# A change to a kernel

A Trainium2 kernel in raw Bass. Each change is traced through the code before it is run; then its result is given, and at the end why.

## The inputs

The reference program's inputs, by name, type and shape:

~~~text
x: float32 [128, 128, 128]
adj: float32 [128, 128, 128]
nodemask: float32 [128, 128]
L0_gnn_W1: float32 [5, 128, 256]
L0_gnn_b1: float32 [5, 256]
L0_gnn_W2: float32 [5, 256, 128]
L0_gnn_b2: float32 [5, 128]
L0_gnn_fusion_w: float32 [5]
L0_ffn_Wg: float32 [8, 128]
L0_ffn_bg: float32 [8]
L0_ffn_W1: float32 [8, 512, 128]
L0_ffn_b1: float32 [8, 512]
L0_ffn_W2: float32 [8, 128, 512]
L0_ffn_b2: float32 [8, 128]
L1_gnn_W: float32 [128, 128]
L1_gnn_b: float32 [128]
L1_ffn_sW1: float32 [128, 128]
L1_ffn_sb1: float32 [128]
L1_ffn_sW2: float32 [128, 128]
L1_ffn_sb2: float32 [128]
L1_ffn_sW3: float32 [128, 128]
L1_ffn_sb3: float32 [128]
L1_ffn_eW1: float32 [4, 128, 128]
L1_ffn_eb1: float32 [4, 128]
L1_ffn_eW2: float32 [4, 128, 64]
L1_ffn_eb2: float32 [4, 64]
L1_ffn_eW3: float32 [4, 64, 128]
L1_ffn_eb3: float32 [4, 128]
L1_ffn_gW: float32 [128, 4]
L1_ffn_gb: float32 [4]
~~~

## The kernel

This version passes the check below. Parts that the changes do not touch are left out, as marked.

~~~python
import numpy as np
import concourse.bass as bass
from concourse import mybir
from contextlib import ExitStack
F32 = mybir.dt.float32
F16 = mybir.dt.float16
F32R = mybir.dt.float32r
I32 = mybir.dt.int32
ALU = mybir.AluOpType
ACT = mybir.ActivationFunctionType
AX = mybir.AxisListType
P = 128
B = 128
N = P
D = P
R = 4
W = R * P
GROUPS = [list(range(25)), [0, 1, 2, 3, 4, 5, 6, 7, 8], [0, 9, 10, 11, 12, 13, 14], [6, 7, 8, 12, 13, 14],
          [3, 4, 5, 9, 10, 11]]
GN = [len(g) for g in GROUPS]
GPT = [P // n for n in GN]
GB = [-(-(-(-B // k)) // R) for k in GPT]
GOFF = [sum(GN[:g]) for g in range(len(GROUPS))]
GR = sum(GN)
NGB = sum(GB)
GHID = 256
E0 = 8
H0 = 512
HC = H0 // P
TILE = 512
NT = (2 * B * N + E0 * (TILE - 1)) // TILE
NTP = NT + NT % 2
TB = 8
NCOL = NTP * R
WW = HC * P + HC * D
EW = WW + HC + 2
E1 = 4
KV = 97
GWID = GHID + 2 * D + 2 + D
BIG = -3.0e38
# ... lines 41 to 47 left out
    before = (i[:, None] < i[None, :]).astype(np.float32)
# ... lines 49 to 68 left out
CF_W = CF_J + NTP
CH_U, CH_1, CH_I, CH_H = 0, P, 2 * P, 3 * P
CH_W = 3 * P + NCOL
def build(nc, x_tok, x_grp, a_grp, w_grp, fus, wg, bg, w_exp, a_t, w_gcn, b_gcn, mask_t,
          w_s, b_s, e_w1, e_w2, e_w3, b_e, b_out, gw, gb, cf_d, ch_d, sel_d, selp_d, out):
    xln_d = nc.dram_tensor("xln_scratch", (B * N, D), F32, kind="Internal").ap()
    y_d = nc.dram_tensor("expert_rows_scratch", (NTP * TILE, D), F32, kind="Internal").ap()
    c_d = [nc.dram_tensor(f"group_rows_scratch{g}", (GB[g] * R * GPT[g] * GN[g], D), F32, kind="Internal").ap()
           for g in range(len(GROUPS))]
    top = ExitStack()
    with top:
        def alloc(ctx, name, shape, dt=F32):
            return ctx.enter_context(nc.sbuf_tensor(name, shape, dt))
        def bank(ctx, name, shape, dt=F32):
            return ctx.enter_context(nc.psum_tensor(name, shape, dt))
        def sem(name):
            return top.enter_context(nc.semaphore(name))
        def pair(name):
            return [sem(name + "_even"), sem(name + "_odd")]
        def turns(eng, n, body):
            body(0, 0, True, False)
            body(0, 1, True, True)
            with eng.Fori(2, n - 1, 2) as i:
                body(i, 0, True, True)
                body(i, 1, True, True)
            body(n, 0, False, True)
        def turns3(eng, n, body):
            body(0, 0, True, False, False)
            body(0, 1, True, True, False)
            with eng.Fori(2, n - 1, 2) as i:
                body(i, 0, True, True, True)
                body(i, 1, True, True, True)
            body(n, 0, False, True, True)
            body(n, 1, False, False, True)
        def turns4(eng, n, body):
            for j in range(4):
                body(j - j % 2, j % 2, True, j >= 1, j >= 2, j >= 3)
            with eng.Fori(4, n - 1, 2) as i:
                body(i, 0, True, True, True, True)
                body(i, 1, True, True, True, True)
            for j in range(n, n + 3):
                body(j - j % 2, j % 2, False, j < n + 1, j < n + 2, True)
# ... lines 111 to 122 left out
        with ExitStack() as ctx:
# ... lines 124 to 185 left out
            with nc.Block() as block:
# ... lines 187 to 191 left out
                    def load(j):
                        sp.dma_start(xg[j % 2][:, :, :], x_grp[j]).then_inc(loaded[j % 2], 16)
                        sp.dma_start(ar[j % 2][:, :, :], a_grp[j]).then_inc(loaded[j % 2], 16)
                    def store(j):
                        g, b = batch_of[j]
                        rows = GPT[g] * GN[g]
                        dst = c_d[g][b * R * rows:(b + 1) * R * rows, :].rearrange("(k r) d -> r k d", r=rows)
                        sp.wait_ge(orl_ready, j + 1)
                        sp.dma_start(dst, orl[j % 2][0:rows, :, :]).then_inc(stored[j % 2], 16)
# ... lines 201 to 220 left out
                def _(pool):
# ... lines 222 to 224 left out
                    plus = ident.unsqueeze(1).to_broadcast([P, R, P])
                    def body(i, p, first, middle, back):
                        j = i + p
                        if first:
                            pool.wait_ge(loaded[p], 16 * i + 32)
                            if middle:
                                pool.wait_ge(y_done, j)
                            nc.gpsimd.tensor_tensor(ag[p][:, :, :], ar[p][:, :, :], plus, ALU.add)\
# ... lines 233 to 242 left out
                def _(act):
# ... lines 244 to 246 left out
                    nc.scalar.activation(fe[:, :], fe[:, :], ACT.Exp).then_inc(fus_exp, 1)
                    def body(i, p, first, middle, back):
                        j = i + p
                        q = 1 - p
                        if middle:
                            act.wait_ge(t_done, j)
                            nc.scalar.activation(yt[:, :], p_t[:, :, :].rearrange("p r d -> p (r d)"), ACT.Copy)\
# ... lines 254 to 265 left out
                def _(pe):
                    def body(i, p, first, middle, back):
                        j = i + p
                        q = 1 - p
                        if middle:
                            pe.wait_ge(xs_ready, j)
                            for k in range(R):
# ... lines 273 to 283 left out
                        if first:
# ... lines 285 to 288 left out
                            last.then_inc(deg_done, 1)
                        if middle:
                            pe.wait_ge(ys_ready, j)
                            for k in range(R):
                                last = nc.tensor.transpose(p_t[:, k, :], ys[:, k, :], ident)
                            last.then_inc(t_done, 1)
                        if back:
# ... lines 296 to 301 left out
                            last.then_inc(o_done, 1)
                        if middle:
                            pe.wait_ge(w_loaded[q], 8 * i + 16 if p else 8 * i)
                            pe.wait_ge(yt_ready, j)
# ... lines 306 to 312 left out
                def _(dve):
# ... lines 314 to 330 left out
                    dve.sem_inc(os_ready, 1)
                    def body(i, p, first, middle, back):
                        j = i + p
                        q = 1 - p
                        if first:
# ... lines 336 to 338 left out
                            last.then_inc(stat_s, 1)
                        if middle:
                            dve.wait_ge(y_done, j)
                            nc.vector.tensor_tensor(ys[:, :, :], p_y[:, :, :],
# ... lines 343 to 357 left out
                        if first:
# ... lines 359 to 364 left out
                            nc.vector.tensor_scalar(nz[p][:, :], nz[p][:, :], -1.0, 1.0, ALU.mult, ALU.add)\
                              .then_inc(dinv_s, 1)
                        if middle:
                            dve.wait_ge(w_loaded[q], 8 * i + 16 if p else 8 * i)
                            if back:
# ... lines 370 to 400 left out
        with ExitStack() as ctx:
            RG = 2 * R
            NB = B // RG
# ... lines 404 to 424 left out
            root_done = sem("r_root_done")
            nb_ready = sem("r_nb_ready")
            xl_ready = sem("r_xl_ready")
            t_done = sem("r_t_done")
# ... lines 429 to 432 left out
            with nc.Block() as block:
                @block.sync
                def _(sp):
                    def load(j, p):
                        for g in range(len(GROUPS)):
                            src = c_d[g][0:B * GN[g], :].rearrange("(b n) d -> n b d", n=GN[g])
                            sp.dma_start(ct[p][GOFF[g]:GOFF[g] + GN[g], :, :], src[:, bass.ds(RG * j, RG), :])\
                              .then_inc(loaded[p], 16)
                    def store(j, p):
                        sp.wait_ge(xl_ready, 2 * j + 2)
                        sp.dma_start(xln_d.rearrange("(b n) d -> n b d", n=N)[:, bass.ds(RG * j, RG), :],
                                     xl[p][:, :, :]).then_inc(stored[p], 16)
# ... lines 445 to 459 left out
                def _(pool):
                    def roots(j, p):
                        pool.wait_ge(pre_ready, j + 1)
                        nc.gpsimd.tensor_tensor(root[p][:, :], pre[p][:, :], mhalf[:, 0:RG], ALU.pow)\
                          .then_inc(root_done, 1)
                    roots(0, 0)
                    roots(1, 1)
                    with pool.Fori(2, NB - 1, 2) as i:
                        for p in range(2):
                            pool.wait_ge(xl_ready, 2 * (i + p) - 2)
                            roots(i + p, p)
                @block.scalar
                def _(act):
                    def body(i, p, first, second, third, last_):
                        j = i + p
                        if third:
                            act.wait_ge(stored[p], 8 * i - 15)
                            act.wait_ge(nb_ready, j - 1)
                            act.sem_inc(passed, 1)
                            for k in range(RG):
# ... lines 480 to 521 left out
                def _(dve):
# ... lines 523 to 526 left out
                    def body(i, p, first, second, third, last_):
# ... lines 528 to 530 left out
                        if third:
                            dve.wait_ge(root_done, j - 1)
                            nc.vector.scalar_tensor_tensor(nb[p][:, :], mv[p][:, :, 0], -1.0, root[p][:, :],
                                                           ALU.mult, ALU.mult).then_inc(nb_ready, 1)
                        if second:
                            rows = xtok[:, bass.ds(RG * b, RG), :]
# ... lines 537 to 612 left out
                def _(pool):
                    nc.gpsimd.memset(zero[:, :], 0.0).then_inc(zero_set, 1)
                @block.sync
                def _(sp):
                    sp.dma_start(wall[:, :, :], w_exp).then_inc(w_loaded, 16)
                    sp.wait_ge(w_loaded, 16)
# ... lines 619 to 626 left out
                    def times_node(m, p):
                        act.wait_ge(hot_s, m + 1)
                        for k in range(2):
                            last = nc.scalar.activation(lp[p][k][:, :, :], hot[k][:, :, :], ACT.Copy,
                                                        scale=cf[:, CF_P:CF_P + 1])
                        last.then_inc(lp_ready, 1)
# ... lines 633 to 674 left out
                    def step(ins):
                        count[0] += 1
                        ins.then_inc(s, 1)
                        dve.wait_ge(s, count[0])
# ... lines 679 to 739 left out
                        def column(k):
                            nc.vector.tensor_tensor(hh[p][k][:, :, :], iota_c[:, :, :],
                                                    hi_h[:, k, tiles].unsqueeze(1).to_broadcast([P, NCOL, TB]),
                                                    ALU.is_equal)
# ... lines 744 to 784 left out
        NC = 13
# ... lines 786 to 839 left out
                    def gather(j, p):
                        nc.gpsimd.tensor_copy(idx[p][:, :], ids[:, bass.ds(j * R, R)]).then_inc(idx_ready, 1)
                        pool.wait_ge(idx_ready, j + 1)
                        pool.sem_inc(passed, 1)
                        for k in range(R):
                            pool.indirect_dma_start(
                                out=xg[p][:, k, :], out_offset=None, in_=xln_d,
                                in_offset=bass.IndirectOffsetOnAxis(ap=idx[p][:, k:k + 1], axis=0))\
                                .then_inc(gathered[p], 16)
# ... lines 849 to 856 left out
                    def evacuate(j, p):
                        act.wait_ge(x_done, j + 1)
                        nc.scalar.activation(xh[p][:, :], p_x[:, :, :].rearrange("p r d -> p (r d)"), ACT.Copy)\
                          .then_inc(xh_ready, 1)
                    def hidden(j, p, c):
                        act.wait_ge(h_done, HC * j + c + 1)
                        act.wait_ge(hl_ready, HC * j + c + 1)
                        nc.scalar.activation(hr[c % 2][:, :], p_h[c][:, :], ACT.Relu, bias=bc[p][:, c:c + 1])\
                          .then_inc(hr_ready, 1)
                        act.wait_ge(hr_ready, HC * j + c + 1)
                        nc.scalar.activation(hh[:, c, :], hr[c % 2][:, :], ACT.Copy).then_inc(hh_ready, 1)
                    def turned(j, i, p):
                        act.wait_ge(yo_done, j + 1)
                        act.wait_ge(stored[p], 8 * i + 1)
                        nc.scalar.activation(yo[p][:, :, :], p_yo[:, :, :], ACT.Copy).then_inc(yo_ready, 1)
                    def turn(i, p, after, before):
                        j = i + p
                        hidden(j, p, 0)
                        hidden(j, p, 1)
                        if after:
                            evacuate(j + 1, 1 - p)
                        hidden(j, p, 2)
                        if before:
                            turned(j - 1, i if p else i - 2, 1 - p)
                        hidden(j, p, 3)
# ... lines 882 to 892 left out
                    def transpose_x(j, p, half):
                        pe.wait_ge(gathered[p], half * 16 * R + 16 * R)
                        for k in range(R):
                            last = nc.tensor.transpose(p_x[:, k, :], xg[p][:, k, :], ident)
                        last.then_inc(x_done, 1)
                    def parts(dst, w_hi, w_lo, a_hi, a_lo, start, stop):
                        nc.tensor.matmul(dst, w_hi, a_hi, start=start, stop=False)
                        nc.tensor.matmul(dst, w_hi, a_lo, start=False, stop=False)
                        return nc.tensor.matmul(dst, w_lo, a_hi, start=False, stop=stop)
                    def up(j, p, c):
                        parts(p_h[c][:, :], wh[p][:, cols1(c)], wl[p][:, cols1(c)], xh[p][:, :], xl[p][:, :],
                              True, True).then_inc(h_done, 1)
                    def down(j, p, c):
                        pe.wait_ge(hl_ready, HC * j + c + 3)
                        last = parts(p_y[p][:, :], wh[p][:, cols2(c)], wl[p][:, cols2(c)], hh[:, c, :], hl[:, c, :],
                                     c == 0, c == HC - 1)
                        if c == HC - 1:
                            last.then_inc(y_done, 1)
                    def transpose_y(j, p):
                        pe.wait_ge(yt_ready, j + 1)
                        if not (isinstance(j, int) and j == 0):
                            pe.wait_ge(yo_ready, j)
                        for k in range(R):
                            last = nc.tensor.transpose(p_yo[:, k, :], yt[p][:, k * P:(k + 1) * P], ident)
                        last.then_inc(yo_done, 1)
# ... lines 918 to 959 left out
                    def take(j, p, w, half, ready):
                        cols = slice(half * H0, (half + 1) * H0)
                        nc.vector.tensor_copy(wh[p][:, cols], w[:, cols]).then_inc(wh_ready, 1)
                        dve.wait_ge(wh_ready, 2 * j + half + 1)
                        nc.vector.tensor_tensor(wl[p][:, cols], w[:, cols], wh[p][:, cols].bitcast(F32),
                                                ALU.subtract).then_inc(ready, 1)
                    def of_tile(j):
                        e = dve.value_load(texp[0:1, bass.ds(j, 1)], min_val=0, max_val=E0 - 1)
                        return wall[:, bass.ds(e, 1), :].rearrange("p a w -> p (a w)")
                    def take_1(j, p, w):
                        nc.vector.tensor_copy(bc[p][:, :], w[:, WW:EW])
                        take(j, p, w, 0, w1_ready)
                    def x_lo(j, p):
                        dve.wait_ge(xh_ready, j + 1)
                        nc.vector.tensor_tensor(xl[p][:, :], p_x[:, :, :].rearrange("p r d -> p (r d)"),
                                                xh[p][:, :].bitcast(F32), ALU.subtract).then_inc(xl_ready, 1)
                    def h_lo(j, c):
                        dve.wait_ge(hh_ready, HC * j + c + 1)
                        nc.vector.tensor_tensor(hl[:, c, :], hr[c % 2][:, :], hh[:, c, :].bitcast(F32), ALU.subtract)\
                          .then_inc(hl_ready, 1)
                    def rows(j, p):
                        dve.wait_ge(y_done, j + 1)
                        nc.vector.tensor_scalar(yt[p][:, :], p_y[p][:, :], bc[p][:, HC:HC + 1], None,
                                                ALU.add).then_inc(yt_ready, 1)
# ... lines 984 to 989 left out
                        if before:
                            rows(j - 1, q)
                        if after and before:
                            dve.wait_ge(yt_ready, j)
                            take_1(j + 1, q, w)
                        h_lo(j, 1)
                        if after:
                            x_lo(j + 1, q)
                        h_lo(j, 2)
                        if after and before:
                            take(j + 1, q, w, 1, w2_ready)
                        h_lo(j, 3)
                    for t in range(2):
                        w = of_tile(t)
                        take_1(t, t, w)
                        take(t, t, w, 1, w2_ready)
                    x_lo(0, 0)
                    turn(0, 0, True, False)
                    turn(0, 1, True, True)
                    with dve.Fori(2, NTP - 3, 2) as i:
                        turn(i, 0, True, True)
                        turn(i, 1, True, True)
                    turn(NTP - 2, 0, True, True)
                    turn(NTP - 2, 1, False, True)
                    rows(NTP - 1, 1)
        with ExitStack() as ctx:
            NB = B // R
            vout = alloc(ctx, "vout", [KV, R, D], F32R)
            selp = alloc(ctx, "selp", [2 * R * E1, R, 2, P], F32R)
            ones = alloc(ctx, "ones_l", [P, 1])
            at = [alloc(ctx, f"at{p}", [P, R, P]) for p in range(2)]
            yg = [alloc(ctx, f"yg{p}", [P, 2, R, D]) for p in range(2)]
            idx = [alloc(ctx, f"idx{p}", [P, 2, R], I32) for p in range(2)]
            st = [alloc(ctx, f"st_l{k}", [P, R, 6]) for k in range(2)]
            mv = [alloc(ctx, f"mv_l{k}", [P, R, 2]) for k in range(2)]
            pre = [alloc(ctx, f"pre_l{k}", [P, 2 * R]) for k in range(2)]
            root = [alloc(ctx, f"root_l{k}", [P, 2 * R]) for k in range(2)]
            rd = alloc(ctx, "rd", [P, R])
            nb = [alloc(ctx, f"nb{k}", [P, R]) for k in range(2)]
            dm = alloc(ctx, "dm", [P, R])
            xn = [alloc(ctx, f"xn{k}", [P, R, D]) for k in range(2)]
            x3t = alloc(ctx, "x3t", [P, W])
            x4t = alloc(ctx, "x4t", [P, W])
            gg = alloc(ctx, "gg", [P, R, D])
            gr = alloc(ctx, "gr", [P, R, D])
            hs = [alloc(ctx, f"hs{k}", [P, W]) for k in range(2)]
            he = [alloc(ctx, f"he{e}", [P, W]) for e in range(E1)]
            rp = [alloc(ctx, f"rp{k}", [P, W]) for k in range(2)]
            rc = [alloc(ctx, f"rc{k}", [P, W]) for k in range(2)]
            cw = alloc(ctx, "cw", [P, R, E1])
            cws = alloc(ctx, "cws", [P, P // (R * E1), R, E1], F32R)
            cwt = alloc(ctx, "cwt", [KV, P], F32R)
            outx = [alloc(ctx, f"outx{p}", [P, R, D]) for p in range(2)]
            sm = [alloc(ctx, f"sm{k}", [P, R, E1]) for k in range(6)]
            sv = [alloc(ctx, f"sv{k}", [P, R]) for k in range(8)]
            p_h = [bank(ctx, f"p_lh{k}", [P, W]) for k in range(2)]
            p_t = bank(ctx, "p_lt", [P, R, D])
            p_hl = bank(ctx, "p_hl", [P, R, D])
            p_ag = bank(ctx, "p_ag", [P, R, D])
            p_sm = bank(ctx, "p_sm", [P, 512])
            p_cb = bank(ctx, "p_cb", [P, R, D])
            p_out = bank(ctx, "p_out", [P, R, D])
            LG, CT = 16, P
            flat = lambda t: t[:, :, :].rearrange("p r d -> p (r d)")
            set_ = sem("l_set")
            v_s = sem("l_v_s")
            cw_s = sem("l_cw_s")
            a_loaded = pair("l_a_loaded")
            gathered = pair("l_gathered")
            idx_ready = sem("l_idx_ready")
            a_ready = sem("l_a_ready")
            x2_ready = sem("l_x2_ready")
            deg_done = sem("l_deg_done")
            pre_ready = [sem(f"l_pre_ready{k}") for k in range(2)]
            root_done = [sem(f"l_root_done{k}") for k in range(2)]
            nb_ready = [sem(f"l_nb_ready{k}") for k in range(2)]
            ln = [sem(f"l_norm_steps{k}") for k in range(2)]
            x3_ready = sem("l_x3_ready")
            rd_ready = sem("l_rd_ready")
            weigh = sem("l_weigh_steps")
            sx = sem("l_router_steps")
            xn_ready = [sem(f"l_xn_ready{k}") for k in range(2)]
            t3_done = sem("l_t3_done")
            t4_done = sem("l_t4_done")
            x3t_ready = sem("l_x3t_ready")
            x4t_ready = sem("l_x4t_ready")
            hl_done = sem("l_hl_done")
            gg_ready = sem("l_gg_ready")
            ag_done = sem("l_ag_done")
            gr_ready = sem("l_gr_ready")
            lg_done = sem("l_lg_done")
            d_ready = sem("l_d_ready")
            exp_done = sem("l_exp_done")
            cw_ready = sem("l_cw_ready")
            ct_done = sem("l_ct_done")
            cwt_ready = sem("l_cwt_ready")
            cb_done = sem("l_cb_done")
            h_done = sem("l_h_done")
            h_ready = sem("l_h_ready")
            rc_ready = sem("l_rc_ready")
            out_done = sem("l_out_done")
            out_ready = sem("l_out_ready")
            stored = pair("l_stored")
            SX = 17
            with nc.Block() as block:
                @block.sync
                def _(sp):
                    def load(j, p):
                        sp.dma_start(at[p][:, :, :], a_t[:, bass.ds(R * j, R), :]).then_inc(a_loaded[p], 16)
                    def store(j, p):
                        sp.wait_ge(out_ready, j + 2)
                        sp.dma_start(out.rearrange("b n d -> n b d")[:, bass.ds(R * j, R), :], outx[p][:, :, :])\
                          .then_inc(stored[p], 16)
                    load(0, 0)
                    load(1, 1)
                    for j in range(2, 4):
                        sp.wait_ge(ag_done, j - 1)
                        load(j, j % 2)
                    with sp.Fori(0, NB - 5, 2) as i:
                        for p in range(2):
                            sp.wait_ge(ag_done, i + p + 3)
                            load(i + p + 4, p)
                            store(i + p, p)
                    for j in range(NB - 4, NB):
                        store(j, j % 2)
                    for p in range(2):
                        sp.wait_ge(stored[p], 8 * NB + 1)
                @block.gpsimd
                def _(pool):
                    def gather(j, p):
                        nc.gpsimd.tensor_copy(idx[p][:, :, :], pos_i[:, :, bass.ds(R * j, R)]).then_inc(idx_ready, 1)
                        pool.wait_ge(idx_ready, j + 1)
                        pool.sem_inc(passed, 1)
                        for c in range(2):
                            for k in range(R):
                                pool.indirect_dma_start(
                                    out=yg[p][:, c, k, :], out_offset=None, in_=y_d,
                                    in_offset=bass.IndirectOffsetOnAxis(ap=idx[p][:, c, k:k + 1], axis=0))\
                                    .then_inc(gathered[p], 16)
                    def plus_one(j, p, n):
                        pool.wait_ge(a_loaded[p], n)
                        nc.gpsimd.tensor_tensor(at[p][:, :, :], at[p][:, :, :],
                                                ident.unsqueeze(1).to_broadcast([P, R, P]), ALU.add)\
                          .then_inc(a_ready, 1)
                    def roots(n, k):
                        pool.wait_ge(pre_ready[k], n)
                        w = (2 - k) * R
                        nc.gpsimd.tensor_tensor(root[k][:, 0:w], pre[k][:, 0:w], mhalf[:, 0:w], ALU.pow)\
                          .then_inc(root_done[k], 1)
                    gather(0, 0)
                    plus_one(0, 0, 16)
                    gather(1, 1)
                    plus_one(1, 1, 16)
                    roots(1, 0)
                    pool.wait_ge(x2_ready, 2)
                    gather(2, 0)
                    with pool.Fori(1, NB - 4, 2) as i:
                        for p in range(2):
                            j = i + p
                            plus_one(j + 1, p, 8 * i + 24)
                            roots(j, 1)
                            roots(j + 1, 0)
                            pool.wait_ge(x2_ready, 2 * j + 2)
                            gather(j + 2, 1 - p)
                    plus_one(NB - 2, 0, 8 * NB)
                    roots(NB - 3, 1)
                    roots(NB - 2, 0)
                    pool.wait_ge(x2_ready, 2 * (NB - 3) + 2)
                    gather(NB - 1, 1)
                    plus_one(NB - 1, 1, 8 * NB)
                    for j in (NB - 2, NB - 1):
                        roots(j, 1)
                        roots(j + 1, 0)
                    roots(NB, 1)
                @block.scalar
                def _(act):
                    act.sem_inc(stored[0], 1)
                    act.sem_inc(stored[1], 1)
                    act.wait_ge(set_, 2)
                    def relu(c, u, dst, bias):
                        act.wait_ge(h_done, 8 * c + u + 1)
                        nc.scalar.activation(dst, p_h[u % 2][:, :], ACT.Relu, bias=bias).then_inc(h_ready, 1)
                    def normalise(j, k, scale):
                        act.wait_ge(nb_ready[k], j + 1)
                        act.sem_inc(passed, 1)
                        for r in range(R):
                            last = nc.scalar.activation(
                                xn[k][:, r, :], xtok[:, bass.ds(R * j + r, 1), :].rearrange("p a d -> p (a d)"),
                                ACT.Identity, scale=scale[:, r:r + 1], bias=nb[k][:, r:r + 1])
                        last.then_inc(xn_ready[k], 1)
                    def body(i, p, first, middle, back, final):
                        j = i + p
                        if back:
                            act.wait_ge(t4_done, j - 1)
                            nc.scalar.activation(x4t[:, :], flat(p_ag), ACT.Copy).then_inc(x4t_ready, 1)
                        if final:
                            act.wait_ge(ct_done, j - 2)
                            nc.scalar.activation(cwt[0:3 * R * E1, :], p_sm[0:3 * R * E1, CT:CT + P], ACT.Copy)\
                              .then_inc(cwt_ready, 1)
                        if middle:
                            act.wait_ge(t3_done, j)
                            nc.scalar.activation(x3t[:, :], flat(p_t), ACT.Copy).then_inc(x3t_ready, 1)
                        if back:
                            act.wait_ge(d_ready, 2 * j - 3)
                            nc.scalar.activation(sm[1][:, :, :], sm[1][:, :, :], ACT.Exp).then_inc(exp_done, 1)
                            relu(j - 2, 0, he[0][:, :], be[:, 0:1])
                            relu(j - 2, 1, he[1][:, :], be[:, 1:2])
                        if middle:
                            act.wait_ge(ag_done, j)
                            for k in range(R):
                                last = nc.scalar.activation(gr[:, k, :], p_ag[:, k, :], ACT.Relu, scale=dm[:, k:k + 1])
                            last.then_inc(gr_ready, 1)
                        if back:
                            relu(j - 2, 2, he[2][:, :], be[:, 2:3])
                            act.wait_ge(d_ready, 2 * j - 2)
                            nc.scalar.activation(sv[4][:, :], sv[4][:, :], ACT.Exp).then_inc(exp_done, 1)
                            relu(j - 2, 3, he[3][:, :], be[:, 3:4])
                        if middle:
                            normalise(j - 1, 1, root[1])
                        if back:
                            relu(j - 2, 4, hs[0][:, :], bs[:, 0:1])
                            relu(j - 2, 5, rp[0][:, :], be[:, E1:E1 + 1])
                            relu(j - 2, 6, rp[1][:, :], be[:, E1 + 1:E1 + 2])
                        if first:
                            normalise(j, 0, rd)
                        if back:
                            relu(j - 2, 7, hs[1][:, :], bs[:, 1:2])
                    turns4(act, NB, body)
                @block.tensor
                def _(pe):
                    def product(c, u, mms):
                        pe.wait_ge(h_ready, 8 * c + u + 1)
                        for dst, lhs, rhs in mms:
                            last = nc.tensor.matmul(dst, lhs, rhs, start=True, stop=True)
                        last.then_inc(h_done, 1)
                    def spread(dst, pair_):
                        for k in range(R):
                            last = nc.tensor.matmul(dst[:, k, :], selp[:, k, pair_, :], cwt[0:2 * R * E1, :],
                                                    start=True, stop=True)
                        last.then_inc(cb_done, 1)
                    def up(c, e):
                        product(c, e, [(p_h[e % 2][:, :], w1[:, e, :], x4t[:, :])])
                    def second(c, u, pair_):
                        a = 2 * pair_
                        product(c, u, [(p_h[u % 2][0:64, :], w2[:, a, :], he[a][:, :]),
                                       (p_h[u % 2][64:128, :], w2[:, a + 1, :], he[a + 1][:, :])])
                    def body(i, p, first, middle, back, final):
                        j = i + p
                        c = j - 2
                        d = j - 3
                        q = 1 - p
                        if back:
                            pe.wait_ge(xn_ready[1], c + 1)
                            for k in range(R):
                                last = nc.tensor.transpose(p_ag[:, k, :], xn[1][:, k, :], ident)
                            last.then_inc(t4_done, 1)
                        if final:
                            pe.wait_ge(cw_ready, d + 1)
                            nc.tensor.transpose(p_sm[:, CT:CT + P],
                                                cws[:, :, :, :].rearrange("p c r e -> p (c r e)").bitcast(F32),
                                                ident).then_inc(ct_done, 1)
                        if final:
                            pe.wait_ge(cwt_ready, d + 1)
                            spread(p_cb, 0)
                        if back:
                            pe.wait_ge(x4t_ready, c + 1)
                            for k in range(R):
                                last = nc.tensor.matmul(p_sm[:, LG + k * E1:LG + (k + 1) * E1],
                                                        x4t[:, k * P:(k + 1) * P], gws[:, :], start=True, stop=True)
                            last.then_inc(lg_done, 1)
                        if final:
                            pe.wait_ge(out_ready, d + 1)
                            nc.tensor.matmul(flat(p_out), cwt[:, :], flat(vout), start=True, stop=False)
                            pe.wait_ge(h_ready, 8 * d + 10)
                            for k in range(R):
                                nc.tensor.matmul(p_out[:, k, :], hs[1][:, k * P:(k + 1) * P], ws[:, 2 * P:3 * P],
                                                 start=False, stop=False)
                        if middle:
                            pe.wait_ge(xn_ready[0], j)
                            for k in range(R):
                                last = nc.tensor.transpose(p_t[:, k, :], xn[0][:, k, :], ident)
                            last.then_inc(t3_done, 1)
                        if back:
                            up(c, 0)
                        if middle:
                            pe.wait_ge(x3t_ready, j)
                            for k in range(R):
                                last = nc.tensor.matmul(p_hl[:, k, :], x3t[:, k * P:(k + 1) * P], wgcn[:, :],
                                                        start=True, stop=True)
                            last.then_inc(hl_done, 1)
                        if back:
                            up(c, 1)
                        if middle:
                            pe.wait_ge(gg_ready, j)
                            for k in range(R):
                                last = nc.tensor.matmul(p_ag[:, k, :], at[q][:, k, :], gg[:, k, :],
                                                        start=True, stop=True)
                            last.then_inc(ag_done, 1)
                        if final:
                            spread(p_hl, 1)
                        if back:
                            up(c, 2)
                        if first:
                            if back:
                                pe.wait_ge(sx, SX * c + 1)
                            pe.wait_ge(a_ready, j + 1)
                            for k in range(R):
                                last = nc.tensor.matmul(p_sm[:, k:k + 1], at[p][:, k, :], ones[:, :],
                                                        start=True, stop=True)
                            last.then_inc(deg_done, 1)
                        if back:
                            up(c, 3)
                        if final:
                            for u in range(2):
                                pe.wait_ge(rc_ready, 2 * d + u + 1)
                                for k in range(R):
                                    last = nc.tensor.matmul(p_out[:, k, :], rc[u][:, k * P:(k + 1) * P], w3[:, u, :],
                                                            start=False, stop=(u == 1 and k == R - 1))
                            last.then_inc(out_done, 1)
                        if back:
                            product(c, 4, [(p_h[0][:, :], ws[:, 0:P], x4t[:, :])])
                            second(c, 5, 0)
                            second(c, 6, 1)
                            product(c, 7, [(p_h[1][:, :], ws[:, P:2 * P], hs[0][:, :])])
                    pe.wait_ge(set_, 4)
                    turns4(pe, NB, body)
                @block.vector
                def _(dve):
                    dve.sem_inc(h_ready, 2)
                    dve.sem_inc(out_ready, 1)
                    nc.vector.memset(ones[:, :], 1.0).then_inc(set_, 1)
                    nc.vector.memset(outx[1][:, 0, :], 1.0)
                    nc.vector.memset(outx[0][:, 0, :], 0.0).then_inc(v_s, 1)
                    dve.wait_ge(v_s, 1)
                    nc.vector.tensor_copy(cwt[:, :], outx[1][0:KV, 0, :])
                    nc.vector.tensor_copy(cws[:, :, :, :].rearrange("p c r e -> p (c r e)"), outx[0][:, 0, :])\
                      .then_inc(set_, 1)
                    nc.vector.tensor_copy(selp[:, :, :, :], selraw[:, :, :, :])
                    nc.vector.tensor_copy(vout[:, :, :], vraw[:, :, :]).then_inc(v_s, 1)
                    dve.wait_ge(v_s, 2)
                    for a, b in ((32, 64), (96, 97)):
                        hi = vout[a:b, :, :].bitcast(F32)
                        nc.vector.tensor_tensor(vout[a:b, :, :], vraw[a:b, :, :], hi, ALU.subtract)\
                          .then_inc(set_, 1)
                    pri = cf[:, CF_PRI + E0 - E1:CF_PRI + E0].unsqueeze(1).to_broadcast([P, R, E1])
                    over = lambda v: v[:, :].unsqueeze(2).to_broadcast([P, R, E1])
                    row = lambda j, r: xtok[:, bass.ds(R * j + r, 1), :].rearrange("p a d -> p (a d)")
                    def largest(src, v):
                        return nc.vector.tensor_reduce(v[:, :], src[:, :, :], AX.X, ALU.max)
                    def same(dst, src, v):
                        return nc.vector.tensor_tensor(dst[:, :, :], src[:, :, :], over(v), ALU.is_equal)
                    def times(dst, src, w):
                        return nc.vector.tensor_tensor(dst[:, :, :], src[:, :, :], w, ALU.mult)
                    def body(i, p, first, middle, back, final):
                        j = i + p
                        b = j - 1
                        def router(ins):
                            ins.then_inc(sx, 1)
                        def after(n):
                            dve.wait_ge(sx, SX * (j - 2) + n)
                        def choice(c, r):
                            ins = nc.vector.scalar_tensor_tensor(row(j, r), yg[p][:, c, r, :],
                                                                 prob[:, c, bass.ds(R * j + r, 1)], row(j, r),
                                                                 ALU.mult, ALU.add)
                            if r == R - 1:
                                ins.then_inc(x2_ready, 1)
                        def gcn_rows(r):
                            ins = nc.vector.scalar_tensor_tensor(gg[:, r, :], bgcn[:, :],
                                                                 root[0][:, R + r:R + r + 1], p_hl[:, r, :],
                                                                 ALU.mult, ALU.add)
                            if r == R - 1:
                                ins.then_inc(gg_ready, 1)
                        def stats(n, k, r):
                            ins = nc.vector.bn_stats(st[k][:, r, :], row(n, r))
                            if r == R - 1:
                                ins.then_inc(ln[k], 1)
                        if first:
                            dve.wait_ge(gathered[p], 64 * i + 128)
                            choice(0, 0)
                            choice(0, 1)
                            choice(0, 2)
                        if final:
                            dve.wait_ge(h_ready, 8 * j - 16)
                            dve.wait_ge(cb_done, 2 * j - 5)
                            nc.vector.tensor_tensor(rc[0][:, :], rp[0][:, :], flat(p_cb), ALU.mult)\
                              .then_inc(rc_ready, 1)
                        if back:
                            dve.wait_ge(lg_done, j - 1)
                            router(nc.vector.tensor_tensor(sm[0][:, :, :],
                                                           p_sm[:, LG:LG + R * E1].rearrange("p (r e) -> p r e", e=E1),
                                                           gbs[:, :].unsqueeze(1).to_broadcast([P, R, E1]), ALU.add))
                        if first:
                            choice(0, 3)
                        if back:
                            after(1)
                            router(largest(sm[0], sv[0]))
                        if first:
                            dve.wait_ge(x2_ready, 2 * j + 1)
                            choice(1, 0)
                        if back:
                            after(2)
                            nc.vector.tensor_tensor(sm[1][:, :, :], sm[0][:, :, :], over(sv[0]), ALU.subtract)\
                              .then_inc(d_ready, 1)
                        if first:
                            choice(1, 1)
                        if middle:
                            dve.wait_ge(hl_done, j)
                            for r in range(R):
                                gcn_rows(r)
                        if back:
                            dve.wait_ge(exp_done, 2 * j - 3)
                            router(nc.vector.tensor_reduce(sv[1][:, :], sm[1][:, :, :], AX.X, ALU.add))
                            after(3)
                            router(nc.vector.reciprocal(sv[1][:, :], sv[1][:, :]))
                            after(4)
                            router(times(sm[2], sm[1], over(sv[1])))
                        if back:
                            after(5)
                            router(largest(sm[2], sv[2]))
                        if first:
                            choice(1, 2)
                        if back:
                            after(6)
                            router(same(sm[4], sm[2], sv[2]))
                        if first:
                            choice(1, 3)
                        if back:
                            after(7)
                            router(times(sm[4], sm[4], pri))
                        if final:
                            dve.wait_ge(h_ready, 8 * j - 15)
                            dve.wait_ge(cb_done, 2 * j - 4)
                            nc.vector.tensor_tensor(rc[1][:, :], rp[1][:, :], flat(p_hl), ALU.mult)\
                              .then_inc(rc_ready, 1)
                        if middle:
                            dve.wait_ge(gr_ready, j)
                            batch = xtok[:, bass.ds(R * b, R), :]
                            nc.vector.tensor_tensor(batch, batch, gr[:, :, :], ALU.add).then_inc(x3_ready, 1)
                        if back:
                            after(8)
                            router(largest(sm[4], sv[7]))
                        if middle:
                            dve.wait_ge(x3_ready, j)
                            dve.sem_inc(passed, 1)
                            stats(b, 1, 0)
                        if back:
                            after(9)
                            router(same(sm[3], sm[4], sv[7]))
                        if middle:
                            stats(b, 1, 1)
                        if back:
                            after(10)
                            router(nc.vector.scalar_tensor_tensor(flat(sm[2]), flat(sm[3]), BIG, flat(sm[2]),
                                                                  ALU.mult, ALU.add))
                        if middle:
                            stats(b, 1, 2)
                        if back:
                            after(11)
                            router(largest(sm[2], sv[3]))
                        if middle:
                            stats(b, 1, 3)
                        if back:
                            after(12)
                            nc.vector.tensor_tensor(sv[4][:, :], sv[3][:, :], sv[2][:, :], ALU.subtract)\
                              .then_inc(d_ready, 1)
                            router(same(sm[4], sm[2], sv[3]))
                        if middle:
                            dve.wait_ge(ln[1], 2 * j - 1)
                            dve.sem_inc(passed, 1)
# ... lines 1459 to 1461 left out
                        if back:
                            after(13)
                            router(times(sm[4], sm[4], pri))
                        if middle:
                            dve.wait_ge(ln[1], 2 * j)
                            nc.vector.tensor_scalar(pre[1][:, 0:R], mv[1][:, :, 1], 1e-5, None, ALU.add)\
# ... lines 1468 to 1482 left out
                        if back:
                            after(16)
                            nc.vector.reciprocal(sv[5][:, :], sv[5][:, :])
                            router(same(sm[5], sm[4], sv[7]))
                        if middle:
                            dve.wait_ge(root_done[1], j)
                            nc.vector.scalar_tensor_tensor(nb[1][:, :], mv[1][:, :, 0], -1.0, root[1][:, 0:R],
                                                           ALU.mult, ALU.mult).then_inc(nb_ready[1], 1)
                        if first:
                            stats(j, 0, 3)
# ... lines 1493 to 1527 left out
                        if first:
                            dve.wait_ge(root_done[0], j + 1)
                            nc.vector.tensor_tensor(dm[:, :], root[0][:, R:2 * R], maskt[:, bass.ds(R * j, R)],
                                                    ALU.mult)
                            nc.vector.tensor_tensor(rd[:, :], root[0][:, 0:R], root[0][:, R:2 * R], ALU.mult)\
                              .then_inc(rd_ready, 1)
                            dve.wait_ge(rd_ready, j + 1)
                            nc.vector.scalar_tensor_tensor(nb[0][:, :], mv[0][:, :, 0], -1.0, rd[:, :],
                                                           ALU.mult, ALU.mult).then_inc(nb_ready[0], 1)
                    turns4(dve, NB, body)
def layout(x, adj, nodemask, L0_gnn_W1, L0_gnn_b1, L0_gnn_W2, L0_gnn_b2, L0_gnn_fusion_w, L0_ffn_Wg, L0_ffn_bg,
# ... lines 1539 to 1584 left out
def kernel(**inputs):
    import concourse.bacc as bacc
    from concourse.bass_utils import run_bass_kernel_spmd
    nc = bacc.Bacc("TRN2", target_bir_lowering=False, num_devices=1)
    arrays, args = {}, []
    for name, a in layout(**{k: np.asarray(v) for k, v in inputs.items()}).items():
        arrays["in_" + name] = np.ascontiguousarray(a)
        args.append(nc.dram_tensor("in_" + name, a.shape, mybir.dt.from_np(a.dtype), kind="ExternalInput").ap())
    out = nc.dram_tensor("out_0", (B, N, D), F32, kind="ExternalOutput").ap()
    build(nc, *args, out)
    r = run_bass_kernel_spmd(nc, [arrays], core_ids=[0])
    return r.results[0]["out_0"]
~~~

## The check

Each version is built for the chip and then run in the instruction-level simulator with its race detector on. The run must end, and the outputs must be finite and agree with the reference within bounds. A version can fail by a data race, a semaphore race, a deadlock, NaN or inf, wrong values, a read of memory that it has not written, or a refusal by the build. The simulator fills memory that was never written with NaN and refuses most reads of bytes that still belong to an earlier tile.

## Change 1, to the kernel above

~~~diff
--- before.py
+++ after.py
@@ -1187,6 +1187,7 @@
                             nc.scalar.activation(cwt[0:3 * R * E1, :], p_sm[0:3 * R * E1, CT:CT + P], ACT.Copy)\
                               .then_inc(cwt_ready, 1)
                         if middle:
+                            normalise(j - 1, 0, rd)
                             act.wait_ge(t3_done, j)
                             nc.scalar.activation(x3t[:, :], flat(p_t), ACT.Copy).then_inc(x3t_ready, 1)
                         if back:
@@ -1210,8 +1211,6 @@
                             relu(j - 2, 4, hs[0][:, :], bs[:, 0:1])
                             relu(j - 2, 5, rp[0][:, :], be[:, E1:E1 + 1])
                             relu(j - 2, 6, rp[1][:, :], be[:, E1 + 1:E1 + 2])
-                        if first:
-                            normalise(j, 0, rd)
                         if back:
                             relu(j - 2, 7, hs[1][:, :], bs[:, 1:2])
                     turns4(act, NB, body)
~~~

### Trace

1. The diff, in order.
 - Hunk 1 adds `normalise(j - 1, 0, rd)` to ScalarE's `middle` part, after the `x4t` copy and the `cwt` copy and before `act.wait_ge(t3_done, j)`.
 - Hunk 2 removes `normalise(j, 0, rd)` under `first`, ahead of relu 7.
 - Touched: `nb_ready[0]`, `passed`, `xtok`, `rd`, `nb[0]`, `xn[0]`, `xn_ready[0]`. No new buffer, shape or bank operand.

2. Trip counts. NB = 32. `first` holds in turns 0..31, `middle` in 1..32. The new call therefore covers batches 0..31 once each: turn 1 waits `nb_ready[0] >= 1`, turn 2 waits 2, turn 32 waits 32. The numbers match one increment per DVE turn. The index `R * (j - 1) + r` has the form that the k=1 call already uses.

3. Does ScalarE now read `rd`, `nb[0]` or `xtok` too late? DVE rewrites `rd` and `nb[0]` at the end of turn j, after `dve.wait_ge(hl_done, j)`. That count follows `x3t_ready` j, `t3_done` j and `xn_ready[0]` j, which is the moved call. Batch j-1 of `xtok` is rewritten after `gr_ready` j, later on the same chain. `xn[0]` is rewritten in turn j+1, after ScalarE waited `t3_done` j. The operands are safe.

4. Is there a cycle? In turn j ScalarE waits for `nb_ready[0]` j, the end of DVE turn j-1. The printed waits of DVE turn j-1 need ScalarE's turn j-1 work (`gr_ready`, `exp_done`), Pool's `roots` and PE's turn j-1. The `x4t` and `cwt` copies ahead of the call need `xn_ready[1]` and `cw_ready`, neither fed by the moved call. PE waits `xn_ready[0]` only after `x4t_ready` and `cwt_ready` have been served. No cycle appears.

5. The removed wait also held back everything later on ScalarE: relu 7 of turn j, and the `x4t` and `cwt` copies of turn j+1, formerly ran after DVE's turn j had ended. Relu 7 touches `p_h[1]` and `hs[1]`, guarded by `h_done`. The `x4t` copy touches `p_ag` and `x4t`, guarded by `t4_done`. Their direct operands are fine.

6. What does an earlier `x4t_ready` release? PE's logits: `p_sm[:, LG + k * E1:...]`, columns 16..31 of the bank `p_sm`. The same bank holds the degrees, `p_sm[:, k:k + 1]`, columns 0..3, which must be consumed by a reader between `deg_done` and `pre_ready[0]`. Pool cannot read PSUM, as the Trainium skill states (PSUM page), so that reader is not Pool. No printed ScalarE line reads those columns, so it is a DVE line among those left out. Can the logits of one turn meet the degree read of the turn before?

7. Turn 2, where `back` holds and `final` does not. PE issues deg(1) in turn 1, then in turn 2 waits `xn_ready[1] >= 1`, transposes, waits `x4t_ready >= 1` and writes logits(0). Before the change, `x4t_ready` 1 came after `normalise(1, 0, rd)`, hence `nb_ready[0] >= 2`, hence `root_done[0] >= 2` and `pre_ready[0]` 2: deg(1) had been read. Now ScalarE's turn 1 ends with `normalise(0, 1, root[1])`, which proves only `nb_ready[1] >= 1`.

8. Where is DVE at `nb_ready[1]` in turn 1? The printed order is that increment, then `stats(j, 0, 3)`, then the left-out stretch 1493-1527, then `root_done[0]`. The variance half of `pre[0]` needs `stats(j, 0, 3)`. The degree half's exact line is not shown; that stretch is its natural place, while the gap 1468-1482 must hold router steps 15 and 16 and the earlier stats. So the DVE read of `p_sm[:, 0:4]` for batch 1 falls after the last event PE has observed.

9. Do different columns excuse it? The Trainium skill's PSUM page says that two engines on one bank and quadrant collide even at disjoint columns. The code respects this: `pe.wait_ge(sx, SX * c + 1)` before the degree matmuls orders their columns 0..3 behind DVE's read of columns 16..31.

10. Later turns have `final`: logits also follow `cwt_ready`, `ct_done` and `cw_ready`. Those may still cover the degree read; the position of `cw_ready` among the left-out lines is unknown. Turn 2 has no such cover.

11. Weighing. Operands, counts and liveness hold. The fault met first is expected in turn 2: PE's logits write into `p_sm` unordered with DVE's read of batch 1's degrees in the same bank. Values would probably stay right, so the race detector is what should report it. The remaining doubt is the unseen line of the degree read. The forecast is a PSUM bank race.

Verdict before the run: it fails with a data race (chance of passing: 22 in 100).

### Result

The version failed with a data race.

~~~text
PsumBankConflict: PSUM bank conflict (core 0): PE WRITE(p_sm) and the earlier DVE READ(p_sm) both use PSUM bank 5, partitions 0-31, and nothing orders them: the earlier instruction is DVE instruction #1739 and engine PE is only synchronized with DVE instructions through #1733.
Prior Instruction I-4279 : DVE TensorScalarPtr wait:S[l_deg_done]>=2 out=[dt.float32@pre_l0_set+4:[[8, 128], [1, 4]]] in=[dt.float32@p_sm_set:[[512, 128], [1, 4]], 0.00000001] op0=AluOpType.add reverse0=False op1=AluOpType.bypass reverse1=False apply_transpose=False is_tensor_scalar_addr=False is_scalar_tensor_tensor=False is_tensor_tensor_scan=False negate_second_output=False 
Current Instruction I-3679 :  PE Matmult wait:S[l_x4t_ready]>=1 out=[dt.float32@p_sm_set+16:[[512, 128], [1, 4]]] in=[dt.float32@gws_set:[[4, 128], [1, 4]], dt.float32@x4t_set:[[512, 128], [1, 128]]] start_tensor_calc=True stop_tensor_calc=True tile_size=(128, 128) tile_position=(0, 0) 
~~~

## Trying a fix

Steps 7 and 8 found this: I-3679, PE's logits after `l_x4t_ready` >= 1, meets I-4279, DVE's degree read after `l_deg_done` >= 2, in bank 5; PE knows DVE only through #1733, short of #1739. PE needs `nb_ready[0] >= j` before its logits; ScalarE's copy can stay early.

~~~diff
--- before.py
+++ after.py
@@ -1252,4 +1252,6 @@
                             spread(p_cb, 0)
                         if back:
+                            if middle:
+                                pe.wait_ge(nb_ready[0], j)
                             pe.wait_ge(x4t_ready, c + 1)
                             for k in range(R):
~~~

The increment to `nb_ready[0]` j ends DVE's turn j-1, after its read of the degrees of batch j-1. That turn needs only earlier PE work, so no cycle is expected. `middle` keeps turn 33 from asking for a 33rd increment out of 32. DVE raises the count in order, so later increments are safe. A second ordering that the moved call used to supply, hidden in left-out lines, is the remaining risk and looks small. Chance of passing: 90 in 100.

The patched version passed the check.

The run confirms that the wait orders the reported pair and that no second fault shows; the patched version was not run on a chip. It is a cure. PE's logits give up overlap with the tail of DVE's turn j-1, which goes on past the degree read to `dm`, `rd` and `nb[0]`. ScalarE's early copy stays. A wait for `root_done[0]` at `j` is another, earlier place, likely also behind the read.

## Why change 1 failed

The rule that decides the case is the message's, and the Trainium skill's PSUM page states it too: a TensorE write and a VectorE read of one bank and quadrant collide, even at disjoint columns, unless something orders them. Before the change the order came from ScalarE's `nb_ready[0] >= 2` ahead of its copy of turn 2. The chip does not arbitrate, so an overlap in time would raise an error and could give the reader wrong data (not run).

The trace in hindsight. The forecast before the run of the change was right. Steps 6 to 8 decided it, and their recount holds. Step 8 placed the degree read by guess among left-out lines ("that stretch is its natural place"); the message confirms the reader and that it comes after the last DVE instruction PE knew of, but not the exact line. Step 10's doubt, whether `cw_ready` covers later turns, was not reached by the failing run, which stopped at the first pair. In the patched version the transpose into `p_sm` under `final` stands ahead of the new wait and behind `cw_ready`, and the run passed, which suggests that it does; the new wait may then be needed in turn 2 alone. Step 11's "Values would probably stay right" was not tested, since the run stopped at the conflict. It cannot be relied on for a chip: the PSUM page reports wrong data for colliding readers, though in a smaller share of a small read such as this one.

To carry over. When a wait moves later on one engine's queue, list the semaphores that engine raises between the old and new positions, and check whether another engine relied on them to order accesses to shared bytes, or to one PSUM bank and quadrant, even at disjoint columns.
